# Graph layer with layer norm, attention mixing, edge aggregation and ternary feed-forward

A Trainium2 kernel in raw Bass, and a series of changes to it. Each change is traced through the code, then its result is given.

The kernel runs one graph layer over 2500 nodes, taken as 20 tiles of 125 rows and, in stage 2, as ten iterations over two matrices and five groups of four tiles. Most float32 matrix products split their operands into a high part, written by the scalar engine, and a low part, written by the vector engine, and `product3` accumulates three matmuls into one of eight PSUM banks. The `sp` queue moves weights and tiles, while the `pool` queue zeroes the dense matrix `A` in DRAM and handles the edge cells. SBUF is laid out by hand in zones that reuse the same bytes in different stages, so `wst` and the later `zx` share the bytes from `E_AT`. Each engine has its own program, and only counted semaphores order one against another.

## The inputs

The reference program's inputs, by name, type and shape:

~~~text
x: float32 [2500, 1024]
src: int32 [42500]
dst: int32 [42500]
edge_weight: float32 [42500]
L0_gnn_W: float32 [1024, 1024]
L0_mix_Wq: float32 [1024, 1024]
L0_mix_bq: float32 [1024]
L0_mix_Wk: float32 [1024, 1024]
L0_mix_bk: float32 [1024]
L0_mix_Wv: float32 [1024, 1024]
L0_mix_bv: float32 [1024]
L0_mix_weights: float32 [16, 64, 64]
L0_ffn_w_gate: float32 [512, 1024]
L0_ffn_w_up: float32 [512, 1024]
L0_ffn_w_down: float32 [1024, 512]
~~~

## The kernel

This version passes the check below. Parts that the changes do not touch are left out, as marked.

~~~python
import numpy as np
import concourse.bass as bass
from concourse import mybir
F32 = mybir.dt.float32
F32R = mybir.dt.float32r
BF16 = mybir.dt.bfloat16
I32 = mybir.dt.int32
U32 = mybir.dt.uint32
ALU = mybir.AluOpType
ACT = mybir.ActivationFunctionType
AX = mybir.AxisListType
P = 128
NODES = 2500
EDGES = 42500
D = 1024
KT = D // P
INNER = 512
HEADS = 16
HD = D // HEADS
ROWS = 125
TILES = NODES // ROWS
GT = 4
GN = GT * ROWS
GROUPS = TILES // GT
LN_EPS = 1e-5
QUANT_EPS = 1e-5
ROUND = 1.5 * 2.0 ** 23
A_PITCH = 2560
CH_BLOCK = 8
PAIRS = CH_BLOCK // 2
FULL = EDGES // P
TAIL = EDGES - FULL * P
AHEAD = 2
PER_IT = 4
ITERS = 2 * GROUPS
BLOCKS = AHEAD + PER_IT * ITERS
CHUNKS = BLOCKS * CH_BLOCK
ROWS_C = CHUNKS + 2 * CH_BLOCK
assert CHUNKS * P >= EDGES
CT = ROWS_C // 4
SBUF_AT = 16640
SMALL_AT = SBUF_AT
KEYS_AT = SMALL_AT + 4096
W_AT = KEYS_AT + 5 * 4 * ROWS_C
S_AT = W_AT + 2 * 4 * KT * D
E_AT = S_AT + 4 * TILES * D
END_AT = 229368
def split_rows(eng, dst, src, sem):
    cut = 112
    eng.dma_start(dst[0:cut], src[0:cut]).then_inc(sem, 16)
    eng.dma_start(dst[cut:ROWS], src[cut:ROWS]).then_inc(sem, 16)
def layer_kernel(nc, x, src, dst, edge_weight, W, Wq, bq, Wk, bk, Wv, bv, mix_w, w_gate, w_up, w_down, out):
    A = nc.dram_tensor("A_dense", (A_PITCH, A_PITCH), F32).ap()
    key_d = nc.dram_tensor("key_rows", (ROWS_C, P), F32).ap()
    ew_d = nc.dram_tensor("weight_rows", (ROWS_C, P), F32).ap()
    xnT_d = nc.dram_tensor("xnT", (TILES, P, KT, ROWS), F32).ap()
    uT_d = nc.dram_tensor("uT", (2, P, KT, NODES), F32).ap()
    z_d = nc.dram_tensor("z", (NODES, D), F32).ap()
    r_d = nc.dram_tensor("r", (NODES, D), F32).ap()
    wT_d = nc.dram_tensor("ternary", (12, P, D), BF16).ap()
    cursor = {}
    def zone(label, at, end):
        cursor[label] = at
        def put(name, shape, dt=F32):
            size = 2 if dt == BF16 else 4
            here = cursor[label]
            cursor[label] = here + (int(np.prod(shape[1:])) * size + 31) // 32 * 32
            assert cursor[label] <= end, (name, cursor[label], end)
            return nc.alloc_sbuf_tensor_at(name, shape, dt, offset=here)
        return put
# ... lines 71 to 99 left out
    away = keys("away", [P, ROWS_C])
    wtot = keys("wtot", [P, ROWS_C])
    dup = keys("dup", [P, ROWS_C])
    late_keys = zone("late_keys", KEYS_AT + 4 * ROWS_C, W_AT)
    s_all = late_keys("s_all", [P, TILES, HEADS])
    assert cursor["late_keys"] <= KEYS_AT + 2 * 4 * ROWS_C
    rs_all = zone("late_away", KEYS_AT + 2 * 4 * ROWS_C, W_AT)("rs_all", [P, TILES, HEADS])
    wz = zone("W", W_AT, S_AT)
    WH = wz("WH", [P, KT, D], F32R)
    WL = wz("WL", [P, KT, D], F32R)
    w1 = zone("W1", W_AT, S_AT)
    XT = w1("XT", [P, 2, KT, ROWS])
    iedge = w1("iedge", [P, 2, ROWS_C], I32)
    kT_sb = w1("kT_sb", [P, 8, P])
    X = zone("S1", S_AT, E_AT)("X", [P, TILES, D])
    s2 = zone("S2", S_AT, E_AT)
    xgH = s2("xgH", [P, 2, KT, GN], F32R)
    xgL = s2("xgL", [P, 2, KT, GN], F32R)
    xg = s2("xg", [P, GT, KT, ROWS])
    zeros = s2("zeros", [P, A_PITCH // 8])
    S = zone("S3", S_AT, E_AT)("S", [P, TILES, D])
    e1 = zone("E1", E_AT, END_AT)
    wst = e1("wst", [P, 2, D])
    keyrow = e1("keyrow", [P, 2, CH_BLOCK * P])
    ewrow = e1("ewrow", [P, 2, CH_BLOCK * P])
    junk = e1("junk", [P, 2, 7, P], BF16)
    bdH = e1("bdH", [P, KT, P], F32R)
    bdL = e1("bdL", [P, KT, P], F32R)
    at = cursor["E1"]
    XN = zone("E1a", at, END_AT)("XN", [P, 2, D])
    e1b = zone("E1b", at, END_AT)
    qH = e1b("qH", [P, 2, GN], F32R)
    qL = e1b("qL", [P, 2, GN], F32R)
    usb = e1b("usb", [P, 2, GN])
    squares = e1b("squares", [P, 2, GN], BF16)
    zx = zone("E2x", E_AT, END_AT)("zx", [P, 2, D])
    e2 = zone("E2", cursor["E2x"], END_AT)
    xt = e2("xt", [P, 2, KT, ROWS])
    xtH = [e2(f"xtH{i}", [P, KT, ROWS], F32R) for i in range(2)]
    xtL = [e2(f"xtL{i}", [P, KT, ROWS], F32R) for i in range(2)]
    bvb = e2("bvb", [P, D])
    at = cursor["E2"]
    e2a = zone("E2a", at, END_AT)
    uu = e2a("uu", [P, 2, 2, GN])
    e2b = zone("E2b", at, END_AT)
    fwb = e2b("fwb", [P, 2, D])
    fqb = e2b("fqb", [P, 2, D], BF16)
    fTb = e2b("fTb", [P, 2, D], BF16)
    w3 = zone("W3", W_AT, S_AT)
    wT = w3("wT", [P, 3, 4, D], BF16)
    SH = w3("SH", [P, 2, D], F32R)
    SL = w3("SL", [P, 2, D], F32R)
    zr = w3("zr", [P, GT, D])
    rc = w3("rc", [P, 2, D])
# ... lines 154 to 156 left out
    AH = [e3(f"AH{i}", [P, GN], F32R) for i in range(2)]
    AL = [e3(f"AL{i}", [P, GN], F32R) for i in range(2)]
# ... lines 159 to 166 left out
    PS = nc.alloc_psum_tensor("PS", [P, 8, 512], F32)
    PS16 = PS[:, :, :].bitcast(BF16)
    def two_banks(slot):
        return PS[:, 2 * slot:2 * slot + 2, :].rearrange("p b n -> p (b n)")
    def by_block(ap):
        return ap.rearrange("p (k n) -> p k n", k=KT)
    def sem(name):
        return nc.alloc_semaphore(name)
    def sems(name, n=2):
        return [sem(f"{name}{i}") for i in range(n)]
    HALF = TILES // 2
    Q_BLOCKS = ITERS * KT // 2
    ZX_END = 32 * (HALF + 1)
    s_Ar = sems("s_Ar", 2)
    s_Azero = sems("s_Azero", 2)
    s_acc = sems("s_acc", GT)
    s_bd = sem("s_bd")
    s_ev0 = sem("s_ev0")
    s_tr0 = sem("s_tr0")
    s_bias = sem("s_bias")
    s_bv = sem("s_bv")
# ... lines 188 to 272 left out
    def product3(o, lh, ll, rh, rl, start, stop):
        nc.tensor.matmul(o, lh, rl, start=start, stop=False)
        nc.tensor.matmul(o, ll, rh, start=False, stop=False)
        return nc.tensor.matmul(o, lh, rh, start=False, stop=stop)
# ... lines 277 to 291 left out
    def edge_flags(dve, b):
        for k in range(2):
            dve.wait_ge(s_pair[k], (b + 1) * (PAIRS // 2))
        cols = bass.ds(b * CH_BLOCK, CH_BLOCK)
        nc.vector.tensor_scalar(dup[:, cols], dup[:, cols], 1.0, None, ALU.min).then_inc(s_flags, 1)
# ... lines 297 to 308 left out
    def _(sp):
# ... lines 310 to 319 left out
        for h in range(2):
            sp.dma_start(by_block(wst[:, 0, :])[h * HD:(h + 1) * HD, :, h * HD:(h + 1) * HD], mw[h]).then_inc(s_bd, 16)
        for g in range(GROUPS):
            split_rows(sp, X[:, g * GT:(g + 1) * GT, :],
# ... lines 324 to 331 left out
        def load_key_rows(b, slot):
            for buf, dram in ((keyrow, key_d), (ewrow, ew_d)):
                sp.dma_start(buf[:, slot, :], dram[bass.ds(b * CH_BLOCK, CH_BLOCK), :].rearrange("(o c) p -> o (c p)", o=1)
                             .to_broadcast([P, CH_BLOCK * P])).then_inc(s_row[slot], 16)
        for b in range(AHEAD):
            load_key_rows(b, b)
        with sp.Fori(0, TILES // 2) as h:
            for i in range(2):
                sp.wait_ge(s_xev[i], h + 1)
                sp.dma_start(xnT_d[bass.ds(h * 2 + i, 1)].rearrange("o p k r -> (o p) (k r)"),
                             XT[:, i].rearrange("p k r -> p (k r)")).then_inc(s_xout[i], 16)
        for i in range(2):
            sp.wait_ge(s_xout[i], 16 * TILES // 2)
        def load_group(g):
            sp.dma_start(xg[:, :, :, :].rearrange("p t k r -> p t (k r)"),
                         xnT_d[bass.ds(g * GT, GT)].rearrange("t p k r -> p t (k r)")).then_inc(s_xg, 16)
        load_group(0)
        for b in range(AHEAD):
            for k in range(2):
                sp.wait_ge(s_pair[k], (b + 1) * (PAIRS // 2))
            load_key_rows(b + AHEAD, b)
        def stage2_group(mat, w, g, first):
            it = g + mat * GROUPS
            if first:
                for j in range(2):
                    if mat or j:
                        pass
                    else:
                        sp.wait_ge(s_tr0, 1)
                    sp.dma_start(wst[:, j, :], w[j * P:(j + 1) * P, :]).then_inc(s_wst[j], 16)
            for hl in (s_xgh, s_xgl):
                sp.wait_ge(hl, it * GT + GT)
            load_group((g + 1) % GROUPS)
            for j in range(KT):
                if first and j + 2 < KT:
                    sp.wait_ge(s_wtr[j % 2], mat * (KT // 2) + j // 2 + 1)
                    sp.dma_start(wst[:, j % 2, :], w[(j + 2) * P:(j + 3) * P, :]).then_inc(s_wst[j % 2], 16)
                if j:
                    out_u(mat, it, g, j - 1)
                elif not first:
                    out_u(mat, it - 1, g - 1, KT - 1)
                elif mat:
                    out_u(mat - 1, it - 1, GROUPS - 1, KT - 1)
                if j % 2:
                    b = it * PER_IT + AHEAD + j // 2
                    for k in range(2):
                        sp.wait_ge(s_pair[k], (b + 1) * (PAIRS // 2))
                    load_key_rows(b + AHEAD, (j // 2) % 2)
        def out_u(mat, it, g, j):
            sp.wait_ge(s_uev[j % 2], it * (KT // 2) + j // 2 + 1)
            sp.dma_start(uT_d[mat, :, j, bass.ds(g * GN, GN)], usb[:, j % 2, :]).then_inc(s_uout[j % 2], 16)
        def load_tile(t, i):
            sp.dma_start(xt[:, i].rearrange("p k r -> p (k r)"),
                         xnT_d[bass.ds(t, 1)].rearrange("o p k r -> (o p) (k r)")).then_inc(s_xt[i], 16)
        def load_units(g, j, jj, slot):
            for m in range(2):
                sp.dma_start(uu[:, slot, m, :], uT_d[m, :, bass.ds(j, 1), bass.ds(g * GN, GN)]
                             .rearrange("p o n -> p (o n)")).then_inc(s_ut[slot], 16)
# ... lines 390 to 394 left out
        for k in range(KT):
            if k >= 2:
                sp.wait_ge(s_w2h, k - 1)
                sp.wait_ge(s_w2l, k - 1)
            sp.dma_start(wst[:, k % 2, :], W[k * P:(k + 1) * P, :]).then_inc(s_wst[k % 2], 16)
            if k == 1:
                for i in range(2):
                    sp.wait_ge(s_uout[i], Q_BLOCKS * 16)
                    sp.wait_ge(s_u[i], Q_BLOCKS)
                    sp.wait_ge(s_sq[i], Q_BLOCKS)
                    sp.wait_ge(s_row[i], 32 * (BLOCKS // 2 + 1))
                    sp.wait_ge(s_pair[i], BLOCKS * PAIRS // 2)
                for i in range(2):
                    sp.wait_ge(s_Azero[i], 8 * A_PITCH // P)
                for i in range(2):
                    load_tile(i, i)
                for i in range(2):
                    load_units(0, i, i, i)
        with sp.Fori(0, TILES // 2) as h:
            for i in range(2):
                sp.wait_ge(s_xth[i], h + 1)
                sp.wait_ge(s_xtl[i], h + 1)
                load_tile((h * 2 + i + 2) % TILES, i)
                u = h * 2 + i + 1
                for jj in range(2):
                    sp.wait_ge(s_s[jj], u)
                    load_units((u // GT) % GROUPS, (u % GT) * 2 + jj, jj, jj)
        sp.wait_ge(s_w2h, KT)
        sp.wait_ge(s_w2l, KT)
        for j in range(KT):
            if j >= 2:
                sp.wait_ge(s_wtr[j % 2], KT + j // 2)
            sp.dma_start(wst[:, j % 2, :], Wv[j * P:(j + 1) * P, :]).then_inc(s_wst[j % 2], 16)
            if j == 1:
                sp.dma_start(bvb[:, :], bv.rearrange("(o n) -> o n", o=1).to_broadcast([P, D])).then_inc(s_bv, 16)
        for i in range(2):
            sp.wait_ge(s_wtr[i], KT + KT // 2)
            sp.wait_ge(s_ut[i], 32 * (TILES + 1))
            sp.wait_ge(s_s[i], TILES)
        def load_x(t, i):
            split_rows(sp, zx[:, i, :], x[bass.ds(t * ROWS, ROWS), :], s_zx[i])
        def load_rows(n):
            f, a = divmod(n % 12, 4)
            if f < 2:
                rows = (w_gate, w_up)[f][a * P:(a + 1) * P, :]
                sp.dma_start(fwb[:, n % 2, :], rows).then_inc(s_fw[n % 2], 16)
            else:
                rows = w_down[2 * a * P:2 * (a + 1) * P, :].rearrange("(b p) n -> p b n", p=P)
                sp.dma_start(fwb[:, n % 2, :].rearrange("p (b n) -> p b n", b=2), rows).then_inc(s_fw[n % 2], 16)
# ... lines 444 to 446 left out
        def stage4_tile(h, i, chunk):
# ... lines 448 to 463 left out
            split_rows(sp, z_d[bass.ds(t * ROWS, ROWS), :], zx[:, i, :], s_xout[i])
            sp.wait_ge(s_xout[i], HALF * 16 + h * 32 + 32)
            load_x(nxt, i)
        for h in range(3):
# ... lines 468 to 478 left out
        def load_A(s, g, i):
            sp.dma_start(Araw[:, i, :], A[bass.ds(s * ROWS, P), bass.ds(g * GN, GN)]).then_inc(s_Ar[i], 16)
# ... lines 481 to 493 left out
        def load_r(t, i):
            split_rows(sp, rt[:, i, :], r_d[bass.ds(t * ROWS, ROWS), :], s_zx[i])
# ... lines 496 to 503 left out
        for i in range(2):
            sp.wait_ge(s_zx[i], ZX_END + 32 * (HALF + 1))
            sp.wait_ge(s_uout[i], Q_BLOCKS * 16 + 32 * HALF)
    @block.gpsimd
    def _(pool):
        pool.memset(wst[:, 0, :], 0.0).then_inc(s_fill, 1)
        pool.memset(ew[:, :], 0.0).then_inc(s_fill, 1)
        for t in (key, away):
# ... lines 512 to 514 left out
        pool.memset(earlier[:, :, :], 1.0).then_inc(s_const, 1)
        pool.memset(eps[:, :], LN_EPS).then_inc(s_const, 1)
        pool.memset(neg_round[:, :], -ROUND).then_inc(s_const, 1)
        pool.wait_ge(s_const, 4)
# ... lines 519 to 524 left out
        for i in range(2):
            pool.wait_ge(s_xout[i], 16 * HALF)
        pool.memset(zeros[:, :], 0.0).then_inc(s_const, 1)
        pool.wait_ge(s_const, 8)
        for i in range(A_PITCH // P):
            if i >= 2:
                pool.wait_ge(s_Azero[i % 2], 16 * (i // 2))
            pool.dma_start(A[i * P:(i + 1) * P, :].rearrange("p (r c) -> p r c", r=8),
                           zeros[:, None, :].to_broadcast([P, 8, A_PITCH // 8])).then_inc(s_Azero[i % 2], 16)
        for i in range(2):
            pool.wait_ge(s_Azero[i], 8 * A_PITCH // P)
        cells = A.rearrange("a (b o) -> (a b) o", o=1)
        with pool.Fori(0, BLOCKS // 2) as h:
            for i in range(2):
                b = h * 2 + i
                cols = bass.ds(b * CH_BLOCK, CH_BLOCK)
                pool.wait_ge(s_flags, b + 1)
                pool.tensor_tensor(to_dummy[:, i, :], away[:, cols], dup[:, cols], ALU.mult).then_inc(s_slot, 1)
                pool.tensor_copy(w_slot[:, i, :], wtot[:, cols]).then_inc(s_slot, 1)
                pool.wait_ge(s_slot, b * 4 + 2)
                pool.tensor_tensor(to_dummy[:, i, :], to_dummy[:, i, :], key[:, cols], ALU.add).then_inc(s_slot, 1)
                pool.wait_ge(s_slot, b * 4 + 3)
                pool.sem_inc(s_go, 1)
                pool.tensor_copy(cell_slot[:, i, :], to_dummy[:, i, :]).then_inc(s_slot, 1)
                pool.wait_ge(s_slot, b * 4 + 4)
                for pr in range(PAIRS):
                    for c in range(2):
# ... lines 552 to 558 left out
        def load_z(g):
            split_rows(pool, zr[:, :, :], z_d[bass.ds(g * GN, GN), :].rearrange("(t r) d -> r t d", r=ROWS), s_zin)
        def store_r(g):
            split_rows(pool, r_d[bass.ds(g * GN, GN), :].rearrange("(t r) d -> r t d", r=ROWS), zr[:, :, :], s_rout)
# ... lines 563 to 578 left out
    def _(act):
        act.wait_ge(s_tr0, 1)
        nc.scalar.activation(bdH[:, :, :], by_block(two_banks(0)), ACT.Copy).then_inc(s_ev0, 1)
        for q in range(2):
            act.wait_ge(s_tr0, q + 2)
            nc.scalar.activation(kT_sb[0:CT, 4 * q:4 * q + 4, :], PS[0:CT, 4 + q, :].rearrange("p (b n) -> p b n", b=4),
                                 ACT.Copy).then_inc(s_ev0, 1)
        act.wait_ge(s_st, TILES)
        act.wait_ge(s_const, 4)
        nc.scalar.activation(std[0:ROWS, :], mv[0:ROWS, :, 1], ACT.Sqrt, bias=eps[0:ROWS, :]).then_inc(s_std, 1)
        with act.Fori(0, TILES // 2) as h:
            for i in range(2):
                act.wait_ge(s_xtr[i], h + 1)
                act.wait_ge(s_xout[i], h * 16)
                nc.scalar.activation(XT[:, i], by_block(two_banks(i))[:, :, 0:ROWS], ACT.Copy).then_inc(s_xev[i], 1)
        def high_of_group_tile(n_group, t):
            nc.scalar.activation(xgH[:, bass.ds(n_group % 2, 1), :, t * ROWS:(t + 1) * ROWS]
                                 .rearrange("p o k r -> p (o k) r"), xg[:, t], ACT.Copy).then_inc(s_xgh, 1)
        act.wait_ge(s_xg, 16)
        for t in range(GT):
            high_of_group_tile(0, t)
        act.wait_ge(s_bias, 32)
        act.wait_ge(s_kout, 32)
        def high_of_rows(mat, j):
            act.wait_ge(s_wtr[j % 2], mat * (KT // 2) + j // 2 + 1)
            nc.scalar.activation(WH[:, :, j * P:(j + 1) * P], by_block(two_banks(j % 2)), ACT.Copy).then_inc(s_wh[j % 2], 1)
        def evacuate_u(it, j):
            m = it * (KT // 2) + j // 2
            act.wait_ge(s_u[j % 2], m + 1)
            act.wait_ge(s_uout[j % 2], m * 16)
            nc.scalar.activation(usb[:, j % 2, :], PS[:, 6 + j % 2, 0:GN], ACT.Copy).then_inc(s_uev[j % 2], 1)
        def stage2_group(mat, g, first):
            it = g + mat * GROUPS
            if first:
                for i in range(2):
                    if mat:
                        act.wait_ge(s_q[i], mat * GROUPS * KT // 2)
                for j in range(2):
                    high_of_rows(mat, j)
            for j in range(KT):
                m = it * (KT // 2) + j // 2
                act.wait_ge(s_q[j % 2], m + 1)
                act.wait_ge(s_u[j % 2], m)
                bias = bqk[:, mat, j:j + 1]
                nc.scalar.activation(qH[:, j % 2, :], PS[:, 4 + j % 2, 0:GN], ACT.Identity, bias=bias)
                nc.scalar.activation(squares[:, j % 2, :], PS[:, 4 + j % 2, 0:GN], ACT.Square, bias=bias,
                                     accum_out=ssq[:, bass.ds(it * KT + j, 1)]).then_inc(s_sq[j % 2], 1)
                if first and j + 2 < KT:
                    high_of_rows(mat, j + 2)
                if j:
                    evacuate_u(it, j - 1)
                elif mat or not first:
                    evacuate_u(it - 1, KT - 1)
                if j == 0:
                    act.wait_ge(s_xg, it * 16 + 32)
                if j < GT:
                    high_of_group_tile(it + 1, j)
# ... lines 636 to 640 left out
        def high_of_tile(i, m):
            act.wait_ge(s_xt[i], m * 16 + 16)
            act.wait_ge(s_mm[i], m)
            nc.scalar.activation(xtH[i][:, :, :], xt[:, i], ACT.Copy).then_inc(s_xth[i], 1)
        act.wait_ge(s_norm, 2)
        nc.scalar.activation(norms[:, 1, :], PS[:, 7, 0:2], ACT.Sqrt).then_inc(s_norm, 1)
        act.wait_ge(s_norm, 6)
        nc.scalar.activation(norms[:, 4, :], norms[:, 3, :], ACT.Exp, scale=-0.5).then_inc(s_norm, 1)
        for k in range(KT):
            act.wait_ge(s_wst[k % 2], 16 * (KT + k // 2 + 1))
            nc.scalar.activation(WH[:, k, :], wst[:, k % 2, :], ACT.Copy).then_inc(s_w2h, 1)
            if k == 0:
                high_of_tile(0, 0)
        act.wait_ge(s_norm, 4)
        with act.Fori(0, HALF) as h:
            for i in range(2):
                high_of_tile(1 - i, h + i)
                for jj in range(2):
                    act.wait_ge(s_ut[jj], (h * 2 + i) * 32 + 32)
                    for m in range(2):
                        nc.scalar.activation(uu[:, jj, m, :], uu[:, jj, m, :], ACT.Exp,
                                             scale=norms[:, 2, m:m + 1]).then_inc(s_exp[jj], 1)
                act.wait_ge(s_mm[i], h + 1)
                nc.scalar.activation(S[0:ROWS, bass.ds(h * 2 + i, 1), :].rearrange("p o n -> p (o n)"),
                                     two_banks(i)[0:ROWS], ACT.Copy).then_inc(s_supev[i], 1)
        for j in range(KT):
            act.wait_ge(s_wtr[j % 2], KT + j // 2 + 1)
            nc.scalar.activation(WH[:, :, j * P:(j + 1) * P], by_block(two_banks(2 + j % 2)), ACT.Copy).then_inc(s_wh[j % 2], 1)
        with act.Fori(0, 3) as h:
# ... lines 670 to 675 left out
        with act.Fori(3, 9) as h:
            for i in range(2):
                high_of_tile(1 - i, h + HALF + i)
                act.wait_ge(s_fr[i], h - 2)
                act.wait_ge(s_ftr[i], h - 3)
                nc.scalar.activation(fqb[:, i, :], fwb[:, i, :], ACT.Identity, bias=neg_round[:, :]).then_inc(s_fq16[i], 1)
                act.wait_ge(s_ftr[i], h - 2)
                act.wait_ge(s_fout[i], (h - 3) * 16)
# ... lines 684 to 686 left out
        def high_of_sources(s, i, m):
            act.wait_ge(s_Ar[i], m * 16 + 16)
            act.wait_ge(s_pe5[i], m)
            nc.scalar.activation(AH[i][0:ROWS, :], Araw[0:ROWS, i, :], ACT.Copy)
            nc.scalar.activation(SH[0:ROWS, i, :], S[0:ROWS, bass.ds(s, 1), :].rearrange("p o n -> p (o n)"),
                                 ACT.Copy).then_inc(s_hi5[i], 1)
        def high_of_pair(g, h):
            for i in range(2):
                high_of_sources(h * 2 + i, i, g * HALF + h)
        def deviation(g):
            act.wait_ge(s_rmv, g + 1)
            nc.scalar.activation(std[0:ROWS, 0:GT], group_mv[0:ROWS, :, 1], ACT.Sqrt, bias=eps[0:ROWS, :]).then_inc(s_std, 1)
        def integers(g, d):
            act.wait_ge(s_rq[d % 2], g * (GT // 2) + d // 2 + 1)
            nc.scalar.activation(rq16[0:ROWS, bass.ds(g * GT + d, 1), :].rearrange("p o n -> p (o n)"),
                                 rc[0:ROWS, d % 2, :], ACT.Identity, bias=neg_round[0:ROWS, :]).then_inc(s_rq16[d % 2], 1)
# ... lines 703 to 716 left out
        def transposed_x(i, m):
            act.wait_ge(s_rtr[i], m + 1)
            act.wait_ge(s_q[i], Q_BLOCKS + m)
            nc.scalar.activation(rqT[:, i, :, 0:ROWS], by_block(PS16[:, 6, :])[:, :, 0:ROWS], ACT.Copy).then_inc(s_rqT[i], 1)
        def silu_gate(t, i, m):
            act.wait_ge(s_q[i], Q_BLOCKS + m + 1)
            act.wait_ge(s_h[i], m)
            nc.scalar.activation(gate[0:ROWS, i, :], PS[0:ROWS, 2 * i, :], ACT.Silu,
                                 scale=g_back[0:ROWS, bass.ds(t, 1)]).then_inc(s_gate[i], 1)
# ... lines 726 to 729 left out
        with act.Fori(0, HALF) as h:
            for i in range(2):
                act.wait_ge(s_hq[i], h + 1)
                act.wait_ge(s_xtr[i], HALF + h)
                nc.scalar.activation(hq16[0:ROWS, i, :], hid[0:ROWS, i, :], ACT.Identity,
                                     bias=neg_round[0:ROWS, :]).then_inc(s_hq16[i], 1)
                silu_gate((h * 2 + i + 1) % TILES, 1 - i, h + i)
                act.wait_ge(s_xtr[i], HALF + h + 1)
                act.wait_ge(s_u[i], Q_BLOCKS + h)
                nc.scalar.activation(hqT[:, i, :, 0:ROWS],
                                     PS16[:, 7, 0:512].rearrange("p (k n) -> p k n", k=4)[:, :, 0:ROWS],
# ... lines 741 to 743 left out
    def _(dve):
        nc.vector.memset(XN[96:P, :, :], 0.0).then_inc(s_pad, 1)
        for h in range(2):
            for c in range(2):
                nc.vector.memset(sel[h * HD:(h + 1) * HD, c:c + 1], float(h == c)).then_inc(s_pad, 1)
        dve.wait_ge(s_fill, 4)
        dve.wait_ge(s_edges, 64)
# ... lines 751 to 753 left out
                                       iedge[0:TAIL, 1, FULL:FULL + 1], ALU.mult, ALU.add).then_inc(s_key, 1)
        dve.wait_ge(s_key, 2)
        nc.vector.tensor_tensor(away[:, :], away[:, :], key[:, :], ALU.subtract).then_inc(s_key, 1)
        dve.wait_ge(s_ev0, 1)
        nc.vector.tensor_tensor(bdL[:, :, :], by_block(two_banks(0)), bdH[:, :, :].bitcast(F32),
                                ALU.subtract).then_inc(s_key, 1)
        for g in range(GROUPS):
            dve.wait_ge(s_x[g], 32)
            if g:
                dve.wait_ge(s_st, 4 * g)
            for t in range(GT):
                for c in range(2):
                    nc.vector.bn_stats(stats[0:ROWS, t, c, :], X[0:ROWS, g * GT + t, c * 512:(c + 1) * 512]).then_inc(s_stc, 1)
            dve.wait_ge(s_stc, 8 * (g + 1))
            for t in range(GT):
                nc.vector.bn_aggr(mv[0:ROWS, g * GT + t, :], stats[0:ROWS, t, :, :].rearrange("p c n -> p (c n)")).then_inc(s_st, 1)
        dve.wait_ge(s_st, TILES)
        dve.wait_ge(s_std, 1)
        nc.vector.reciprocal(rstd[0:ROWS, :], std[0:ROWS, :]).then_inc(s_rstd, 1)
        dve.wait_ge(s_rstd, 1)
        dve.wait_ge(s_pad, 5)
        with dve.Fori(0, TILES // 2) as h:
            for i in range(2):
                t = h * 2 + i
                dve.wait_ge(s_xtr[i], h)
                nc.vector.tensor_scalar(XN[0:ROWS, i, :], X[0:ROWS, bass.ds(t, 1), :].rearrange("p o n -> p (o n)"),
                                        mv[0:ROWS, bass.ds(t, 1), 0], rstd[0:ROWS, bass.ds(t, 1)],
                                        ALU.subtract, ALU.mult).then_inc(s_xn[i], 1)
        dve.wait_ge(s_const, 6)
        dve.wait_ge(s_ew, 32)
        for b in range(AHEAD):
            dve.wait_ge(s_row[b], 32)
            for i in range(PAIRS):
                edge_pair(dve, b * PAIRS + i, b * (PAIRS // 2) + i // 2, b, i)
            edge_flags(dve, b)
        def low_of_group_tile(n_group, t, n):
            dve.wait_ge(s_xgh, n)
            cols = (bass.ds(n_group % 2, 1), slice(None), slice(t * ROWS, (t + 1) * ROWS))
            nc.vector.tensor_tensor(xgL[(slice(None),) + cols].rearrange("p o k r -> p (o k) r"), xg[:, t],
                                    xgH[(slice(None),) + cols].rearrange("p o k r -> p (o k) r").bitcast(F32),
                                    ALU.subtract).then_inc(s_xgl, 1)
        for t in range(GT):
            low_of_group_tile(0, t, t + 1)
        def low_of_rows(mat, j):
            dve.wait_ge(s_wh[j % 2], mat * (KT // 2) + j // 2 + 1)
            cols = slice(j * P, (j + 1) * P)
            nc.vector.tensor_tensor(WL[:, :, cols], by_block(two_banks(j % 2)), WH[:, :, cols].bitcast(F32),
                                    ALU.subtract).then_inc(s_wl[j % 2], 1)
        def stage2_group(mat, g, first):
            it = g + mat * GROUPS
            if first:
                for j in range(2):
                    low_of_rows(mat, j)
            for j in range(KT):
                m = it * (KT // 2) + j // 2
                dve.wait_ge(s_sq[j % 2], m + 1)
                nc.vector.scalar_tensor_tensor(qL[:, j % 2, :], PS[:, 4 + j % 2, 0:GN], bqk[:, mat, j:j + 1],
                                               qH[:, j % 2, :].bitcast(F32), ALU.add,
                                               ALU.subtract).then_inc(s_ql[j % 2], 1)
                if first and j + 2 < KT:
                    low_of_rows(mat, j + 2)
                if j < GT:
                    low_of_group_tile(it + 1, j, it * GT + GT + j + 1)
                b = it * PER_IT + AHEAD + j // 2
                if j % 2 == 0:
                    dve.wait_ge(s_row[(j // 2) % 2], (it * (PER_IT // 2) + AHEAD // 2 + j // 4 + 1) * 32)
                for i in range(2):
                    edge_pair(dve, b * PAIRS + (j % 2) * 2 + i, b * (PAIRS // 2) + j % 2, (j // 2) % 2, (j % 2) * 2 + i)
                if j % 2:
                    edge_flags(dve, b)
# ... lines 824 to 827 left out
        for i in range(2):
            dve.wait_ge(s_sq[i], ITERS * KT // 2)
        nc.vector.tensor_reduce(norms[:, 0, :], ssq[:, :].rearrange("p (m n) -> p m n", m=2), AX.X, ALU.add).then_inc(s_norm, 1)
        dve.wait_ge(s_norm, 3)
        nc.vector.reciprocal(norms[:, 2, :], norms[:, 1, :]).then_inc(s_norm, 1)
        dve.wait_ge(s_norm, 4)
        nc.vector.tensor_tensor(norms[:, 3, :], PS[:, 7, 0:2], norms[:, 2, :], ALU.mult).then_inc(s_norm, 1)
        dve.wait_ge(s_norm, 5)
        nc.vector.tensor_tensor(norms[:, 3, :], norms[:, 3, :], norms[:, 2, :], ALU.mult).then_inc(s_norm, 1)
        dve.wait_ge(s_norm, 7)
        nc.vector.tensor_scalar(norms[:, 5, :], norms[:, 4, :], HD ** -0.5, None, ALU.mult).then_inc(s_norm, 1)
        dve.wait_ge(s_norm, 8)
        nc.vector.tensor_tensor(norms[:, 6, 0:1], norms[:, 5, 0:1], norms[:, 5, 1:2], ALU.mult).then_inc(s_norm, 1)
        def low_of_tile(i, m):
            dve.wait_ge(s_xth[i], m + 1)
            nc.vector.tensor_tensor(xtL[i][:, :, :], xt[:, i], xtH[i][:, :, :].bitcast(F32), ALU.subtract).then_inc(s_xtl[i], 1)
        for k in range(KT):
            dve.wait_ge(s_w2h, k + 1)
            nc.vector.tensor_tensor(WL[:, k, :], wst[:, k % 2, :], WH[:, k, :].bitcast(F32), ALU.subtract).then_inc(s_w2l, 1)
            if k == 0:
                low_of_tile(0, 0)
        dve.wait_ge(s_norm, 9)
        with dve.Fori(0, HALF) as h:
            for i in range(2):
                u = h * 2 + i
                low_of_tile(1 - i, h + i)
                for jj in range(2):
                    dve.wait_ge(s_exp[jj], u * 2 + 2)
                    nc.vector.scalar_tensor_tensor(uu[:, jj, 0, :], uu[:, jj, 0, :], norms[:, 6, 0:1], uu[:, jj, 1, :],
                                                   ALU.mult, ALU.mult).then_inc(s_phi[jj], 1)
                for jj in range(2):
                    dve.wait_ge(s_s[jj], u + 1)
                    nc.vector.tensor_copy(s_all[0:ROWS, bass.ds((u // GT) * GT, GT), bass.ds(((u % GT) * 2 + jj) * 2, 2)],
                                          PS[0:ROWS, 4 + jj, 0:2 * GT].rearrange("p (d n) -> p d n", n=2)).then_inc(s_scp[jj], 1)
        for jj in range(2):
            dve.wait_ge(s_scp[jj], TILES)
        dve.wait_ge(s_slot, 4 * BLOCKS)
        nc.vector.reciprocal(rs_all[0:ROWS], s_all[0:ROWS]).then_inc(s_rs, 1)
        for j in range(KT):
            dve.wait_ge(s_wh[j % 2], KT + j // 2 + 1)
            cols = slice(j * P, (j + 1) * P)
            nc.vector.tensor_tensor(WL[:, :, cols], by_block(two_banks(2 + j % 2)), WH[:, :, cols].bitcast(F32),
                                    ALU.subtract).then_inc(s_wl[j % 2], 1)
# ... lines 871 to 873 left out
        def stage4_tile(h, i):
# ... lines 875 to 879 left out
            for step, sums in enumerate((s_all, rs_all)):
                dve.wait_ge(s_vc, t * 3 + 1 + step)
                nc.vector.tensor_tensor(v_heads, v_heads, sums[0:ROWS, bass.ds(t, 1), :].rearrange("p o n -> p (o n)")[:, :, None]
                                        .to_broadcast([ROWS, HEADS, HD]), ALU.mult).then_inc(s_vc, 1)
            dve.wait_ge(s_vc, t * 3 + 3)
            dve.wait_ge(s_zx[i], h * 32 + 32)
            nc.vector.tensor_tensor(zx[0:ROWS, i, :], v, zx[0:ROWS, i, :], ALU.add).then_inc(s_z[i], 1)
        with dve.Fori(0, 3) as h:
            for i in range(2):
# ... lines 889 to 894 left out
        dve.wait_ge(s_fc, 1)
        nc.vector.reciprocal(wq_sc[:, :, 1], wq_sc[:, :, 0]).then_inc(s_fc, 1)
        dve.wait_ge(s_fc, 2)
        nc.vector.reciprocal(wq_sc[:, :, 2], wq_sc[:, :, 1]).then_inc(s_fc, 1)
        dve.wait_ge(s_fc, 3)
        with dve.Fori(3, 9) as h:
# ... lines 901 to 912 left out
        def low_of_sources(s, i, m):
            dve.wait_ge(s_hi5[i], m + 1)
            nc.vector.tensor_tensor(AL[i][0:ROWS, :], Araw[0:ROWS, i, :], AH[i][0:ROWS, :].bitcast(F32), ALU.subtract)
            nc.vector.tensor_tensor(SL[0:ROWS, i, :], S[0:ROWS, bass.ds(s, 1), :].rearrange("p o n -> p (o n)"),
                                    SH[0:ROWS, i, :].bitcast(F32), ALU.subtract).then_inc(s_lo5[i], 1)
        def low_of_pair(g, h):
            for i in range(2):
                low_of_sources(h * 2 + i, i, g * HALF + h)
# ... lines 921 to 933 left out
            dve.wait_ge(s_rst, g * 8 + 8)
            dve.sem_inc(s_go2, 1)
            for d in range(GT):
                last = nc.vector.bn_aggr(group_mv[0:ROWS, d, :], stats[0:ROWS, d, :, :].rearrange("p c n -> p (c n)"))
            last.then_inc(s_rmv, 1)
        def inverse_deviation(g):
            dve.wait_ge(s_std, g + 2)
            nc.vector.reciprocal(rstd[0:ROWS, 0:GT], std[0:ROWS, 0:GT]).then_inc(s_rstd, 1)
            dve.wait_ge(s_rstd, g + 2)
        def quantise_r(g, d):
            i, n = d % 2, (g * GT + d) * 4
            c, back = rc[0:ROWS, i, :], x_back[0:ROWS, bass.ds(g * GT + d, 1)]
            dve.wait_ge(s_rq16[i], g * (GT // 2) + d // 2)
            nc.vector.tensor_scalar(c, zr[0:ROWS, d, :], group_mv[0:ROWS, d, 0:1], rstd[0:ROWS, d:d + 1],
                                    ALU.subtract, ALU.mult).then_inc(s_c5, 1)
            dve.wait_ge(s_c5, g * GT + d + 1)
            nc.vector.tensor_reduce(f_sc[0:ROWS, d:d + 1], c, AX.X, ALU.max, apply_absolute_value=True).then_inc(s_f6, 1)
            dve.wait_ge(s_f6, n + 1)
            nc.vector.tensor_scalar(back, f_sc[0:ROWS, d:d + 1], QUANT_EPS, 1.0 / 127.0, ALU.max, ALU.mult).then_inc(s_f6, 1)
            dve.wait_ge(s_f6, n + 2)
            dve.sem_inc(s_go2, 1)
            nc.vector.reciprocal(f_sc[0:ROWS, d:d + 1], back).then_inc(s_f6, 1)
            dve.wait_ge(s_f6, n + 3)
            nc.vector.tensor_scalar(c, c, f_sc[0:ROWS, d:d + 1], 127.0, ALU.mult, ALU.min).then_inc(s_f6, 1)
            dve.wait_ge(s_f6, n + 4)
            nc.vector.tensor_scalar(c, c, -128.0, ROUND, ALU.max, ALU.add).then_inc(s_rq[i], 1)
        with dve.Fori(0, HALF) as h:
# ... lines 961 to 979 left out
        nc.vector.tensor_scalar(u_back[0:ROWS, :], x_back[0:ROWS, :], wq_sc[0:ROWS, 1, 2:3], None, ALU.mult)
        nc.vector.tensor_scalar(g_back[0:ROWS, :], x_back[0:ROWS, :], wq_sc[0:ROWS, 0, 2:3], None, ALU.mult).then_inc(s_fb, 1)
        dve.wait_ge(s_fb, 1)
        with dve.Fori(0, HALF) as h:
# ... lines 984 to 1008 left out
    def _(pe):
        def transposes(slot, rows):
            for k in range(KT):
                last = nc.tensor.transpose(by_block(two_banks(slot))[:, k, :], rows[:, k * P:(k + 1) * P], ident[:, :])
            return last
# ... lines 1014 to 1031 left out
        def transpose_rows(mat, j):
            m = mat * (KT // 2) + j // 2
            pe.wait_ge(s_wst[j % 2], m * 16 + 16)
            pe.wait_ge(s_wh[j % 2], m)
            pe.wait_ge(s_wl[j % 2], m)
            transposes(j % 2, wst[:, j % 2, :]).then_inc(s_wtr[j % 2], 1)
        def maps(it, j):
            m = it * (KT // 2) + j // 2
            pe.wait_ge(s_ql[j % 2], m + 1)
            pe.wait_ge(s_uev[j % 2], m)
            product3(PS[:, 6 + j % 2, 0:GN], bdH[:, j, :], bdL[:, j, :], qH[:, j % 2, :], qL[:, j % 2, :],
                     True, True).then_inc(s_u[j % 2], 1)
        def stage2_group(mat, g, first):
            it = g + mat * GROUPS
            if first:
                for j in range(2):
                    transpose_rows(mat, j)
            pe.wait_ge(s_xgl, it * GT + GT)
            for j in range(KT):
                m = it * (KT // 2) + j // 2
                if first:
                    pe.wait_ge(s_wl[j % 2], mat * (KT // 2) + j // 2 + 1)
                pe.wait_ge(s_sq[j % 2], m)
                pe.wait_ge(s_ql[j % 2], m)
                cols = slice(j * P, (j + 1) * P)
                for k in range(KT):
                    rh, rl = (b[:, bass.ds(it % 2, 1), k, :].rearrange("p o n -> p (o n)") for b in (xgH, xgL))
                    last = product3(PS[:, 4 + j % 2, 0:GN], WH[:, k, cols], WL[:, k, cols], rh, rl,
                                    k == 0, k == KT - 1)
                last.then_inc(s_q[j % 2], 1)
                if first and j + 2 < KT:
                    transpose_rows(mat, j + 2)
                if j:
                    maps(it, j - 1)
                elif mat or not first:
                    maps(it - 1, KT - 1)
        for mat in range(2):
            stage2_group(mat, 0, True)
            with pe.Fori(1, GROUPS) as g:
                stage2_group(mat, g, False)
        maps(ITERS - 1, KT - 1)
        pe.wait_ge(s_norm, 1)
        pe.wait_ge(s_uev[1], Q_BLOCKS)
        nc.tensor.matmul(PS[:, 7, 0:2], earlier[:, 0, :], norms[:, 0, :], start=True, stop=True).then_inc(s_norm, 1)
        def tile_products(i, ready=None, half_ready=None):
            order = [(k, c) for k in range(KT) for c in range(2)]
            if half_ready:
                order = [(k, c) for c in range(2) for k in range(KT)]
            for k, c in order:
                if ready is not None and c == 0:
                    pe.wait_ge(ready, k + 1)
                if half_ready and k == 0:
                    half_ready(c)
                cols = slice(c * 512, (c + 1) * 512)
                last = product3(PS[0:ROWS, 2 * i + c, :], xtH[i][:, k, :], xtL[i][:, k, :], WH[:, k, cols],
                                WL[:, k, cols], k == 0, k == KT - 1)
            last.then_inc(s_mm[i], 1)
        pe.wait_ge(s_pad, 5)
        def map_sums(u):
            for jj in range(2):
                pe.wait_ge(s_phi[jj], u + 1)
                pe.wait_ge(s_scp[jj], u)
                for d in range(GT):
                    last = nc.tensor.matmul(PS[0:ROWS, 4 + jj, 2 * d:2 * d + 2], uu[:, jj, 0, d * ROWS:(d + 1) * ROWS],
                                            sel[:, :], start=True, stop=True)
                last.then_inc(s_s[jj], 1)
        for i in range(2):
            pe.wait_ge(s_xtl[i], 1)
# ... lines 1100 to 1104 left out
                pe.wait_ge(s_supev[i], h)
                tile_products(i)
                map_sums(h * 2 + i)
        def transpose_rows_v(j):
            pe.wait_ge(s_wst[j % 2], (KT + KT // 2 + j // 2) * 16 + 16)
            pe.wait_ge(s_wl[j % 2], KT + j // 2)
            transposes(2 + j % 2, wst[:, j % 2, :]).then_inc(s_wtr[j % 2], 1)
        def rows_of_half(c):
            for j in range(4 * c + 2 if c else 0, 4 * c + 6 if not c else KT):
                transpose_rows_v(j)
            for k in range(2):
                pe.wait_ge(s_wl[k], KT + 2 * c + 2)
        for jj in range(2):
            pe.wait_ge(s_scp[jj], TILES)
        for i in range(2):
            pe.wait_ge(s_xtl[i], HALF + 1)
# ... lines 1121 to 1182 left out
        def down_blocks(c, k):
            return wT[:, 2, 2 * c:2 * c + 2, :].rearrange("p a (b n) -> p (a b) n", b=2)[:, :, k * P:(k + 1) * P]
# ... lines 1185 to 1221 left out
_INS = ['x', 'src', 'dst', 'edge_weight', 'L0_gnn_W', 'L0_mix_Wq', 'L0_mix_bq', 'L0_mix_Wk', 'L0_mix_bk',
        'L0_mix_Wv', 'L0_mix_bv', 'L0_mix_weights', 'L0_ffn_w_gate', 'L0_ffn_w_up', 'L0_ffn_w_down']
def kernel(**inputs):
# ... lines 1225 to 1228 left out
    for name in _INS:
        a = np.ascontiguousarray(inputs[name])
        arrays["in_" + name] = a
        args.append(nc.dram_tensor("in_" + name, a.shape, mybir.dt.from_np(a.dtype), kind="ExternalInput").ap())
    args.append(nc.dram_tensor("out_r", (NODES, D), F32, kind="ExternalOutput").ap())
# ... lines 1234 to 1237 left out
~~~

## The check

Each version is built for the chip and then run in the instruction-level simulator with its race detector on. The run must end, and the outputs must be finite and agree with the reference within bounds. A version can fail by a data race (a PSUM bank conflict among them), a semaphore race, a deadlock, NaN or inf, wrong values, a read of memory that it has not written, or a refusal by the build. The simulator fills memory that was never written with NaN and refuses most reads of bytes that still belong to an earlier tile.

## Change 1, to the kernel above

~~~diff
--- before.py
+++ after.py
@@ -419,8 +419,6 @@
                 for jj in range(2):
                     sp.wait_ge(s_s[jj], u)
                     load_units((u // GT) % GROUPS, (u % GT) * 2 + jj, jj, jj)
-        sp.wait_ge(s_w2h, KT)
-        sp.wait_ge(s_w2l, KT)
         for j in range(KT):
             if j >= 2:
                 sp.wait_ge(s_wtr[j % 2], KT + j // 2)
~~~

The change deletes the `sp` queue's waits for `s_w2h` and `s_w2l` to reach `KT` ahead of the loads of `Wv` into `wst`. Two things are to be checked: whether the remaining waits on `s_s` order every read of `wst` by the `WH` and `WL` copies before those loads, and whether tile zero's products wait for all `KT` blocks of `WL`.

The copies into `WH` read `wst` on the scalar engine, and the subtractions into `WL` read it on the vector engine behind `dve.wait_ge(s_w2h, k + 1)`. The eighth subtraction therefore follows all eight copies. The `scalar_tensor_tensor` that raises `s_phi[jj]` comes after this loop on the vector queue, which the Trainium skill's page on PSUM calls a strict FIFO. `map_sums(u)` waits for `s_phi[jj]` at `u + 1` before it raises `s_s[jj]`, and `sp` waits for `s_s[jj]` at 1 to 20. All sixteen reads of `wst` lie behind these waits, so the loads of `Wv` come after them.

`tile_products`, when it is given a semaphore as `ready`, carries its own wait, `pe.wait_ge(ready, k + 1)`, ahead of each block's first product, up to 8. The vector loop still adds 8 to `s_w2l`. The deleted lines stood on `sp` behind `s_s[jj]` at 20, which `map_sums(19)` supplies after the tile products on the same tensor queue. They never held back tile zero, and no tensor instruction loses a wait.

Verdict: it passes the check.

Result: the version passed the check.

## Change 2, on top of change 1

~~~diff
--- before.py
+++ after.py
@@ -132,16 +132,17 @@
     qL = e1b("qL", [P, 2, GN], F32R)
     usb = e1b("usb", [P, 2, GN])
     squares = e1b("squares", [P, 2, GN], BF16)
-    zx = zone("E2x", E_AT, END_AT)("zx", [P, 2, D])
-    e2 = zone("E2", cursor["E2x"], END_AT)
+    e2 = zone("E2", E_AT, END_AT)
     xt = e2("xt", [P, 2, KT, ROWS])
     xtH = [e2(f"xtH{i}", [P, KT, ROWS], F32R) for i in range(2)]
     xtL = [e2(f"xtL{i}", [P, KT, ROWS], F32R) for i in range(2)]
     bvb = e2("bvb", [P, D])
     at = cursor["E2"]
     e2a = zone("E2a", at, END_AT)
+    wst2 = e2a("wst2", [P, 2, D])
     uu = e2a("uu", [P, 2, 2, GN])
     e2b = zone("E2b", at, END_AT)
+    zx = e2b("zx", [P, 2, D])
     fwb = e2b("fwb", [P, 2, D])
     fqb = e2b("fqb", [P, 2, D], BF16)
     fTb = e2b("fTb", [P, 2, D], BF16)
@@ -178,7 +179,7 @@
     Q_BLOCKS = ITERS * KT // 2
     ZX_END = 32 * (HALF + 1)
     s_Ar = sems("s_Ar", 2)
-    s_Azero = sems("s_Azero", 2)
+    s_Azero = sem("s_Azero")
     s_acc = sems("s_acc", GT)
     s_bd = sem("s_bd")
     s_ev0 = sem("s_ev0")
@@ -404,8 +405,7 @@
                     sp.wait_ge(s_sq[i], Q_BLOCKS)
                     sp.wait_ge(s_row[i], 32 * (BLOCKS // 2 + 1))
                     sp.wait_ge(s_pair[i], BLOCKS * PAIRS // 2)
-                for i in range(2):
-                    sp.wait_ge(s_Azero[i], 8 * A_PITCH // P)
+                sp.wait_ge(s_Azero, 16 * A_PITCH // P)
                 for i in range(2):
                     load_tile(i, i)
                 for i in range(2):
@@ -422,8 +422,10 @@
         for j in range(KT):
             if j >= 2:
                 sp.wait_ge(s_wtr[j % 2], KT + j // 2)
-            sp.dma_start(wst[:, j % 2, :], Wv[j * P:(j + 1) * P, :]).then_inc(s_wst[j % 2], 16)
+            sp.dma_start(wst2[:, j % 2, :], Wv[j * P:(j + 1) * P, :]).then_inc(s_wst[j % 2], 16)
             if j == 1:
+                sp.wait_ge(s_w2h, KT)
+                sp.wait_ge(s_w2l, KT)
                 sp.dma_start(bvb[:, :], bv.rearrange("(o n) -> o n", o=1).to_broadcast([P, D])).then_inc(s_bv, 16)
         for i in range(2):
             sp.wait_ge(s_wtr[i], KT + KT // 2)
@@ -526,11 +528,10 @@
         pool.wait_ge(s_const, 8)
         for i in range(A_PITCH // P):
             if i >= 2:
-                pool.wait_ge(s_Azero[i % 2], 16 * (i // 2))
+                pool.wait_ge(s_Azero, 16 * (i - 1))
             pool.dma_start(A[i * P:(i + 1) * P, :].rearrange("p (r c) -> p r c", r=8),
-                           zeros[:, None, :].to_broadcast([P, 8, A_PITCH // 8])).then_inc(s_Azero[i % 2], 16)
-        for i in range(2):
-            pool.wait_ge(s_Azero[i], 8 * A_PITCH // P)
+                           zeros[:, None, :].to_broadcast([P, 8, A_PITCH // 8])).then_inc(s_Azero, 16)
+        pool.wait_ge(s_Azero, 16 * A_PITCH // P)
         cells = A.rearrange("a (b o) -> (a b) o", o=1)
         with pool.Fori(0, BLOCKS // 2) as h:
             for i in range(2):
@@ -1069,7 +1070,6 @@
                 stage2_group(mat, g, False)
         maps(ITERS - 1, KT - 1)
         pe.wait_ge(s_norm, 1)
-        pe.wait_ge(s_uev[1], Q_BLOCKS)
         nc.tensor.matmul(PS[:, 7, 0:2], earlier[:, 0, :], norms[:, 0, :], start=True, stop=True).then_inc(s_norm, 1)
         def tile_products(i, ready=None, half_ready=None):
             order = [(k, c) for k in range(KT) for c in range(2)]
@@ -1106,7 +1106,7 @@
         def transpose_rows_v(j):
             pe.wait_ge(s_wst[j % 2], (KT + KT // 2 + j // 2) * 16 + 16)
             pe.wait_ge(s_wl[j % 2], KT + j // 2)
-            transposes(2 + j % 2, wst[:, j % 2, :]).then_inc(s_wtr[j % 2], 1)
+            transposes(2 + j % 2, wst2[:, j % 2, :]).then_inc(s_wtr[j % 2], 1)
         def rows_of_half(c):
             for j in range(4 * c + 2 if c else 0, 4 * c + 6 if not c else KT):
                 transpose_rows_v(j)
~~~

The change moves `zx` into `e2b`, starts `E2` at `E_AT`, stages `Wv` in a new `wst2`, merges `s_Azero` into one semaphore and drops a wait on `s_uev[1]`. Two things are to be checked: whether `wait_ge(s_Azero, 16 * (i - 1))` is sound with two DMAs in flight, and whether `xt` is loaded only when its bytes are free of `wst`.

`A_PITCH // P` is 20, so the `pool` queue issues twenty DMAs that each add 16 to the one `s_Azero`. At `i` = 2 DMAs 0 and 1 are both in flight, and the wait asks for 16. The Trainium skill's DMA page says that each engine posts its own +1, so DMA 0, DMA 1 or a mixture of both can supply 16. The wait names no particular DMA, which is a semaphore race. A chip's data would survive this fault: the DMAs write disjoint rows of `A` from an unchanging `zeros`, and the closing wait for 320 needs every increment.

`xt` now takes 8000 bytes from `E_AT`, where `wst` takes 8192. `load_tile(0, 0)` and `load_tile(1, 1)` are issued at `k == 1`, after the loads of `W` into both halves of `wst`, with no wait on `s_w2h` or `s_w2l`. That is a second fault. The lost `s_uev[1]` wait leaves bank 7 unordered, a third. Both come later: `load_tile` stands behind `s_Azero` at 320, and the `norms` matmul stands behind ten stage 2 iterations.

Verdict: it fails with a semaphore race.

Result: the version failed with a semaphore race.

~~~text
SemaphoreRace: Pool (I-1180) waits for semaphore $102 s_Azero >= 16, which can be met by Pool (I-1177) (incremented it to 16) and also by Pool (I-1178) (incremented it to 32): on hardware the wait may pass after either.
~~~

## Change 3, on top of change 1

~~~diff
--- before.py
+++ after.py
@@ -132,16 +132,17 @@
     qL = e1b("qL", [P, 2, GN], F32R)
     usb = e1b("usb", [P, 2, GN])
     squares = e1b("squares", [P, 2, GN], BF16)
-    zx = zone("E2x", E_AT, END_AT)("zx", [P, 2, D])
-    e2 = zone("E2", cursor["E2x"], END_AT)
+    e2 = zone("E2", E_AT, END_AT)
     xt = e2("xt", [P, 2, KT, ROWS])
     xtH = [e2(f"xtH{i}", [P, KT, ROWS], F32R) for i in range(2)]
     xtL = [e2(f"xtL{i}", [P, KT, ROWS], F32R) for i in range(2)]
     bvb = e2("bvb", [P, D])
     at = cursor["E2"]
     e2a = zone("E2a", at, END_AT)
+    wst2 = e2a("wst2", [P, 2, D])
     uu = e2a("uu", [P, 2, 2, GN])
     e2b = zone("E2b", at, END_AT)
+    zx = e2b("zx", [P, 2, D])
     fwb = e2b("fwb", [P, 2, D])
     fqb = e2b("fqb", [P, 2, D], BF16)
     fTb = e2b("fTb", [P, 2, D], BF16)
@@ -422,8 +423,10 @@
         for j in range(KT):
             if j >= 2:
                 sp.wait_ge(s_wtr[j % 2], KT + j // 2)
-            sp.dma_start(wst[:, j % 2, :], Wv[j * P:(j + 1) * P, :]).then_inc(s_wst[j % 2], 16)
+            sp.dma_start(wst2[:, j % 2, :], Wv[j * P:(j + 1) * P, :]).then_inc(s_wst[j % 2], 16)
             if j == 1:
+                sp.wait_ge(s_w2h, KT)
+                sp.wait_ge(s_w2l, KT)
                 sp.dma_start(bvb[:, :], bv.rearrange("(o n) -> o n", o=1).to_broadcast([P, D])).then_inc(s_bv, 16)
         for i in range(2):
             sp.wait_ge(s_wtr[i], KT + KT // 2)
@@ -1069,7 +1072,6 @@
                 stage2_group(mat, g, False)
         maps(ITERS - 1, KT - 1)
         pe.wait_ge(s_norm, 1)
-        pe.wait_ge(s_uev[1], Q_BLOCKS)
         nc.tensor.matmul(PS[:, 7, 0:2], earlier[:, 0, :], norms[:, 0, :], start=True, stop=True).then_inc(s_norm, 1)
         def tile_products(i, ready=None, half_ready=None):
             order = [(k, c) for k in range(KT) for c in range(2)]
@@ -1106,7 +1108,7 @@
         def transpose_rows_v(j):
             pe.wait_ge(s_wst[j % 2], (KT + KT // 2 + j // 2) * 16 + 16)
             pe.wait_ge(s_wl[j % 2], KT + j // 2)
-            transposes(2 + j % 2, wst[:, j % 2, :]).then_inc(s_wtr[j % 2], 1)
+            transposes(2 + j % 2, wst2[:, j % 2, :]).then_inc(s_wtr[j % 2], 1)
         def rows_of_half(c):
             for j in range(4 * c + 2 if c else 0, 4 * c + 6 if not c else KT):
                 transpose_rows_v(j)
~~~

The change moves `zx` into `e2b`, starts `E2` at `E_AT`, stages `Wv` in a new `wst2`, re-adds the `s_w2h` and `s_w2l` waits before `bvb`, and drops a wait on `s_uev[1]`. Two things are to be checked: whether `PS[:, 7]` is evacuated before the `norms` matmul writes it, and whether `xt` is loaded only when `wst` no longer needs its bytes.

`maps(9, 7)` writes `PS[:, 7, 0:500]` after `s_uev[1]` reaches 39, and raises `s_u[1]` to 40. The scalar engine's `evacuate_u` for that block waits for `s_u[1]` at 40, then reads bank 7 and raises `s_uev[1]` to 40. Right after `maps`, the tensor engine now waits only for `s_norm` at 1. That comes from a vector reduction behind `s_sq[i]` at 40, and `maps(9, 7)` itself, through `s_ql[1]`, already lies behind `s_sq[1]` at 40. Nothing places the matmul on `PS[:, 7, 0:2]` behind the fortieth evacuation. The Trainium skill's PSUM page makes a tensor write against a scalar read in one bank and quadrant a collision, and two columns not yet copied could be replaced. This is a data race.

`xt` now takes 8000 bytes from `E_AT`, inside the 8192 of `wst`. `load_tile` at `k == 1` overwrites freshly loaded `W` rows without awaiting `s_w2h` or `s_w2l`, a second fault. It is likely met later, because `load_tile` stands behind `s_uout[i]` at 640, which needs that evacuation and its store.

Verdict: it fails with a data race.

Result: the version failed with a data race.

~~~text
PsumBankConflict: PSUM bank conflict (core 0): PE WRITE(PS) and the earlier Activation READ(PS) both use PSUM bank 7, partitions 0-31, and nothing orders them: the earlier instruction is Activation instruction #324 and engine PE is only synchronized with Activation instructions through #322. Two engines may not access one 2048-byte PSUM bank within the same 32-partition quadrant at the same time, reads included and whether or not their bytes overlap (here partitions 0-127 on Activation and 0-127 on PE): the bank is one single-ported RAM per partition and the hardware does not arbitrate. On trn2 the NEFF runs to completion and NRT reports TRAINIUM_NC_ERROR_TYPE_PSUM_COLLISION (NRT_EXEC_COMPLETED_WITH_ERR, code 1004), a colliding read can return corrupted data and a colliding Activation or DVE write is mostly dropped; measured for every pairing of a PE write, an Activation read or write and a DVE read or write in one block, clean across quadrants and across banks. Order the two with a semaphore wait, or put them on different banks. (neuron-cc's scheduler fences such pairs, in a pass concourse does not run; Tile serializes the accesses to each PSUM bank.)
[cut]
~~~
